# A change to a kernel

A Trainium2 kernel in raw Bass. Each change is traced through the code before it is run; then its result is given, and at the end why.

## The inputs

The reference program's inputs, by name, type and shape:

~~~text
x: float32 [64, 32, 128]
ctx_2048: float32 [64, 257, 256]
L0_xattn_w_qkv: float32 [384, 128]
L0_xattn_w_proj: float32 [128, 128]
L0_xattn_b_proj: float32 [128]
L0_attn_time_maa_x: float32 [1, 1, 128]
L0_attn_time_maa_w: float32 [1, 1, 128]
L0_attn_time_maa_k: float32 [1, 1, 128]
L0_attn_time_maa_v: float32 [1, 1, 128]
L0_attn_time_maa_r: float32 [1, 1, 128]
L0_attn_time_maa_g: float32 [1, 1, 128]
L0_attn_time_maa_w1: float32 [128, 160]
L0_attn_time_maa_w2: float32 [5, 32, 128]
L0_attn_time_decay: float32 [1, 1, 128]
L0_attn_time_decay_w1: float32 [128, 64]
L0_attn_time_decay_w2: float32 [64, 128]
L0_attn_time_faaaa: float32 [16, 8]
L0_attn_W_r: float32 [128, 128]
L0_attn_W_k: float32 [128, 128]
L0_attn_W_v: float32 [128, 128]
L0_attn_W_g: float32 [128, 128]
L0_attn_W_o: float32 [128, 128]
L0_attn_ln_w: float32 [128]
L0_attn_ln_b: float32 [128]
L0_ffn_gate_w: float32 [128, 8]
L0_ffn_Wg: float32 [8, 128, 352]
L0_ffn_Wu: float32 [8, 128, 352]
L0_ffn_Wd: float32 [8, 352, 128]
L0_ffn_Sg: float32 [128, 176]
L0_ffn_Su: float32 [128, 176]
L0_ffn_Sd: float32 [176, 128]
~~~

## The kernel

This version passes the check below. Parts that the changes do not touch are left out, as marked.

~~~python
from contextlib import ExitStack
import concourse.bass as bass
from concourse import mybir
F32 = mybir.dt.float32
F32R = mybir.dt.float32r
ALU = mybir.AluOpType
ACT = mybir.ActivationFunctionType
AX = mybir.AxisListType
P = 128
C = 128
B = 64
N = 32
NT = B * N // P
BLK = 512
NB = B * N // BLK
TPB = BLK // P
SPB = BLK // N
H = 16
D = C // H
G = 4
HG = H // G
NCTX = 257
KC = 2
KEYS = NCTX + N
LN_EPS = 1e-5
GN_EPS = 1e-5 * 64
TM = 32
TD = 64
# ... lines 29 to 34 stand in the diff
TIME_W_DMAS = 20
FFN_W_DMAS = 10
def expert_chunks(width):
    n = -(-width // P)
    size = -(-width // (16 * n)) * 16
    return [(s, min(size, width - s)) for s in range(0, width, size)]
def perceiver_layer(nc, t, out):
# ... lines 42 to 44 left out
    with ExitStack() as whole:
        def sem(name):
            return whole.enter_context(nc.semaphore(name))
        def sb(name, shape, scope=whole):
            return scope.enter_context(nc.sbuf_tensor(name, shape, F32))
        psum = whole.enter_context(nc.psum_tensor("psum", [P, 8, BLK], F32))
        bank = [psum[:, i, :] for i in range(8)]
        x_res = sb("x_res", [P, NT, C])
        x_cen = sb("x_cen", [P, NT, C])
        x_sq = sb("x_sq", [P, NT, C])
        ln_T = sb("ln_T", [P, B * N])
        ln_sum = sb("ln_sum", [P, NT])
        ln_negmean = sb("ln_negmean", [P, NT])
        ln_sqsum = sb("ln_sqsum", [P, NT])
        ln_var = sb("ln_var", [P, NT])
        ln_rstd = sb("ln_rstd", [P, NT])
        minus_half = sb("minus_half", [P, NT])
        ones = sb("ones", [P, G])
        ident = sb("ident", [P, P])
# ... lines 64 to 70 left out
        decay_w1 = sb("decay_w1", [P, TD])
        decay_w2 = sb("decay_w2", [TD, C])
        w_time = sb("w_time", [P, 5, C])
        param_rows = sb("param_rows", [NPAR, C])
# ... lines 75 to 81 stand in the diff
        s_time_w_in = sem("s_time_w_in")
        s_ffn_w_in = sem("s_ffn_w_in")
        s_x_in = [sem(f"s_x_in{i}") for i in range(NB)]
# ... lines 85 to 89 left out
        s_ln_var = sem("s_ln_var")
        s_ln_rstd = sem("s_ln_rstd")
        s_ln_norm = sem("s_ln_norm")
        s_ln_turned = sem("s_ln_turned")
        s_ln_T = sem("s_ln_T")
        s_const = sem("s_const")
        def ln_vector(v, which, x_ready=None):
            at = NB * which
            def centre(n):
                tiles = slice(TPB * n, TPB * n + TPB)
# ... lines 100 to 108 left out
            def variance(n):
                tiles = slice(TPB * n, TPB * n + TPB)
# ... lines 111 to 129 left out
        def ln_scalar_square(act, which, blocks):
            for n in blocks:
                tiles = slice(TPB * n, TPB * n + TPB)
                act.wait_ge(s_ln_cen, NB * which + n + 1)
                nc.scalar.activation(x_sq[:, tiles, :], x_cen[:, tiles, :], ACT.Square).then_inc(s_ln_sq, 1)
# ... lines 135 to 138 left out
        def ln_gpsimd(pool, which):
            for n in range(NB):
                tiles = slice(TPB * n, TPB * n + TPB)
                pool.wait_ge(s_ln_var, NB * which + n + 1)
                nc.gpsimd.tensor_tensor(ln_rstd[:, tiles], ln_var[:, tiles], minus_half[:, tiles],
                                        ALU.pow).then_inc(s_ln_rstd, 1)
        def ln_tensor(pe, which, banks):
            for n in range(NB):
                pe.wait_ge(s_ln_norm, NB * which + n + 1)
                if n >= 2:
                    pe.wait_ge(s_ln_T, NB * which + n - 1)
                for k in range(TPB):
                    last = pe.transpose(bank[banks[n % 2]][:, P * k:P * k + P], x_cen[:, TPB * n + k, :], ident[:])
                last.then_inc(s_ln_turned, 1)
        with ExitStack() as scope:
# ... lines 154 to 213 left out
            S_BANK = [(0, 1), (2, 3)]
            PT_BANK = [4, 5]
            KEY_BANK = bank[6]
# ... lines 217 to 234 left out
            def _(sp):
# ... lines 236 to 253 left out
                sp.dma_start(mix_w2[:], mix_w2_rows[0:4 * TM, :]).then_inc(s_time_w_in, 16)
                sp.dma_start(mix_w2_last[:], mix_w2_rows[4 * TM:5 * TM, :]).then_inc(s_time_w_in, 16)
                sp.dma_start(decay_w1[:], t["L0_attn_time_decay_w1"]).then_inc(s_time_w_in, 16)
                sp.dma_start(decay_w2[:], t["L0_attn_time_decay_w2"]).then_inc(s_time_w_in, 16)
                for k, name in enumerate(["W_r", "W_k", "W_v", "W_g", "W_o"]):
                    sp.dma_start(w_time[:, k, :], t["L0_attn_" + name]).then_inc(s_time_w_in, 16)
                for k, name in enumerate(["time_maa_x", "time_maa_w", "time_maa_k", "time_maa_v", "time_maa_r",
                                          "time_maa_g", "time_decay"]):
                    sp.dma_start(param_rows[k:k + 1, :], t["L0_attn_" + name].rearrange("a b c -> (a b) c")).then_inc(s_time_w_in, 16)
                sp.dma_start(param_rows[PAR_BONUS:PAR_BONUS + 1, :],
                             t["L0_attn_time_faaaa"].rearrange("(a h) d -> a (h d)", a=1)).then_inc(s_time_w_in, 16)
                for k, name in ((PAR_LN_W, "ln_w"), (PAR_LN_B, "ln_b")):
                    sp.dma_start(param_rows[k:k + 1, :], t["L0_attn_" + name].rearrange("(a c) -> a c", a=1)).then_inc(s_time_w_in, 16)
                def expert_weights(turn):
                    if turn == 1:
                        sp.dma_start(w_gate[:], t["L0_ffn_Wg"].rearrange("e h i -> h e i")).then_inc(s_ffn_w_in, 16)
                    elif turn == 2:
# ... lines 271 to 277 stand in the diff
                        sp.dma_start(ws_gate[:], t["L0_ffn_Sg"]).then_inc(s_ffn_w_in, 16)
                        sp.dma_start(ws_up[:], t["L0_ffn_Su"]).then_inc(s_ffn_w_in, 16)
                        for k, (start, size) in enumerate(expert_chunks(IS)):
                            sp.dma_start(ws_down[0:size, k, :], t["L0_ffn_Sd"][start:start + size, :]).then_inc(s_ffn_w_in, 16)
# ... lines 282 to 286 left out
                with sp.Fori(TURNS_WITH_WEIGHTS + 1, B // NSLOT) as turn:
# ... lines 288 to 290 left out
            def _(pool):
# ... lines 292 to 302 left out
                g.affine_select(out=ident[:], in_=ident[:], compare_op=ALU.not_equal, fill=1.0, base=0,
                                pattern=[[-1, P]], channel_multiplier=1)
                g.affine_select(out=head_of[:], in_=head_of[:], compare_op=ALU.is_ge, fill=0.0, base=0,
                                pattern=[[-D, H]], channel_multiplier=1)
                link(g.affine_select(out=quad_of[:], in_=quad_of[:], compare_op=ALU.is_ge, fill=0.0, base=0,
                                     pattern=[[-N, G]], channel_multiplier=1))
                g.affine_select(out=head_of[:], in_=head_of[:], compare_op=ALU.is_ge, fill=0.0, base=D - 1,
                                pattern=[[D, H]], channel_multiplier=-1)
# ... lines 311 to 355 left out
                def step(b, u):
                    if not first(b, 1):
                        pack_own(b - 1, (u + 1) % 2)
                    if not (isinstance(b, int) and b == B - 1):
                        ready_q(b + 1, (u + 1) % 2)
                    ready_v(b, u, u % 2)
                    if not first(b, 1):
                        spread(b - 1, (u + 1) % 2)
# ... lines 364 to 403 left out
                def step(b, u):
                    par = u % 2
                    keys_out(b, (u + 1) % 2, (u + 1) % 2, not first(b, 1),
                             not (isinstance(b, int) and b == B - 1))
                    for h in range(2):
                        act.wait_ge(s_max, 2 * b + (h + 1))
                        if h == 0 and not first(b, 2):
                            act.wait_ge(s_pT, 2 * b - 2)
                            act.wait_ge(s_probs_own, b - 1)
                            act.wait_ge(s_inv, b - 1)
                        for k in range(2):
                            gr = 2 * h + k
                            last = nc.scalar.activation(probs[:, par, gr, :], bank[S_BANK[h][k]][:, 0:KEYS], ACT.Exp,
                                                        bias=neg_max[:, par, gr:gr + 1],
                                                        accum_out=row_sum[:, par, gr:gr + 1])
                        last.then_inc(s_exp, 1)
# ... lines 420 to 585 left out
        w_split = {(name, part): whole.enter_context(nc.sbuf_tensor(f"{name}_{part}", shape, F32R))
                   for name, shape in (("gate", [P, E, I]), ("up", [P, E, I]), ("shared_gate", [P, IS]), ("shared_up", [P, IS]))
                   for part in ("high", "low")}
        s_w_high = sem("s_w_high")
        s_w_low = sem("s_w_low")
        def weight_parts(name, e):
            routed, shared = {"gate": (w_gate, ws_gate), "up": (w_up, ws_up)}[name]
            if e < E:
                return routed[:, e, :], w_split[name, "high"][:, e, :], w_split[name, "low"][:, e, :]
            return shared[:], w_split["shared_" + name, "high"][:], w_split["shared_" + name, "low"][:]
        splits = [(name, e) for e in range(E + 1) for name in ("gate", "up")]
        with ExitStack() as scope:
            def tile(name, shape):
                return sb(name, shape, scope)
# ... lines 600 to 613 left out
            key = tile("key", [P, 2, BLK])
            value = tile("value", [P, BLK])
            gate = tile("gate", [P, 2, BLK])
# ... lines 617 to 638 left out
            PROD, Y, POST = (4, 5), bank[6], bank[7]
# ... lines 640 to 871 left out
            def _(v):
                ln_vector(v, 1)
                v.wait_ge(s_params, 1)
                for s in order:
# ... lines 876 to 933 left out
                    elif s[0] == "mean":
# ... lines 935 to 939 left out
                        nc.vector.tensor_tensor(y_cen[:], y_sum[:], POST, ALU.subtract).then_inc(s_y_cen, 1)
                    elif s[0] in ("inverse0", "inverse1"):
                        half = int(s[0][-1])
                        part = slice(BLK // 2 * half, BLK // 2 * (half + 1))
# ... lines 944 to 946 left out
                        nc.vector.reciprocal(y_rstd[:, part], y_std[:, part]).then_inc(s_y_rstd, 1)
                    elif s[0] == "norm":
# ... lines 949 to 951 left out
                        nc.vector.tensor_tensor(y_norm[:], y_cen[:], y_rstd[:], ALU.mult).then_inc(s_y_norm, 1)
                    elif s[0] == "output":
                        v.wait_ge(s_out, n + 1)
# ... lines 955 to 1033 stand in the diff
                for n in range(NB):
                    if n == 1:
# ... lines 1036 to 1096 stand in the diff
                done = [0]
                def step(ins):
                    done[0] += 1
                    ins.then_inc(s_top, 1)
                    v.wait_ge(s_top, done[0])
# ... lines 1102 to 1156 stand in the diff
        'L0_attn_time_decay', 'L0_attn_time_decay_w1', 'L0_attn_time_decay_w2', 'L0_attn_time_faaaa',
        'L0_attn_W_r', 'L0_attn_W_k', 'L0_attn_W_v', 'L0_attn_W_g', 'L0_attn_W_o',
        'L0_attn_ln_w', 'L0_attn_ln_b', 'L0_ffn_gate_w', 'L0_ffn_Wg', 'L0_ffn_Wu', 'L0_ffn_Wd',
        'L0_ffn_Sg', 'L0_ffn_Su', 'L0_ffn_Sd']
def kernel(**inputs):
# ... lines 1162 to 1167 left out
    for name in _INS:
        a = _np.ascontiguousarray(inputs[name])
        arrays[f"in_{name}"] = a
        handles[name] = nc.dram_tensor(f"in_{name}", a.shape, _mybir.dt.from_np(a.dtype), kind="ExternalInput").ap()
    out = nc.dram_tensor("out_0", (B, N, C), F32, kind="ExternalOutput").ap()
# ... lines 1173 to 1175 left out
~~~

## The check

Each version is built for the chip and then run in the instruction-level simulator with its race detector on. The run must end, and the outputs must be finite and agree with the reference within bounds. A version can fail by a data race, a semaphore race, a deadlock, NaN or inf, wrong values, a read of memory that it has not written, or a refusal by the build. The simulator fills memory that was never written with NaN and refuses most reads of bytes that still belong to an earlier tile.

## Change 1, to the kernel above

~~~diff
--- before.py
+++ after.py
@@ -29,6 +29,11 @@
 E = 8
 I = 352
 IS = 176
+TOP = 2
+TOKENS = B * N
+SLOTS = P
+NTILE = (TOP * TOKENS + E * (SLOTS - 1)) // SLOTS
+DROW = 384
 PAR_X, PAR_W, PAR_K, PAR_V, PAR_R, PAR_G, PAR_DECAY, PAR_BONUS, PAR_LN_W, PAR_LN_B = range(10)
 NPAR = 10
 W_R, W_K, W_V, W_G, W_O = range(5)
@@ -75,7 +80,7 @@
         gate_w = sb("gate_w", [P, E])
         w_gate = sb("w_gate", [P, E, I])
         w_up = sb("w_up", [P, E, I])
-        w_down = sb("w_down", [P, E, len(expert_chunks(I)), C])
+        w_down = sb("w_down", [P, E * DROW])
         ws_gate = sb("ws_gate", [P, IS])
         ws_up = sb("ws_up", [P, IS])
         ws_down = sb("ws_down", [P, len(expert_chunks(IS)), C])
@@ -271,7 +276,7 @@
                         sp.dma_start(w_up[:], t["L0_ffn_Wu"].rearrange("e h i -> h e i")).then_inc(s_ffn_w_in, 16)
                     elif turn == 3:
                         for k, (start, size) in enumerate(expert_chunks(I)):
-                            sp.dma_start(w_down[0:size, :, k, :],
+                            sp.dma_start(w_down[:].rearrange("p (e k c) -> p e k c", e=E, c=C)[0:size, :, k, :],
                                          t["L0_ffn_Wd"][:, start:start + size, :].rearrange("e i c -> i e c")).then_inc(s_ffn_w_in, 16)
                     else:
                         sp.dma_start(gate_w[:], t["L0_ffn_gate_w"]).then_inc(s_ffn_w_in, 16)
@@ -955,79 +960,213 @@
                         tiles = slice(TPB * n, TPB * n + TPB)
                         nc.vector.tensor_tensor(x_res[:, tiles, :], x_res[:, tiles, :],
                                                 POST.rearrange("p (t c) -> p t c", c=C), ALU.add).then_inc(s_x2, 1)
+        w_flat = {key: w[:].rearrange("p e i -> p (e i)") for key, w in w_split.items() if key[0] in ("gate", "up")}
+        x_rows = nc.dram_tensor("x_rows", (TOKENS, C), F32, kind="Internal").ap()
+        y_rows = nc.dram_tensor("y_rows", (1 + TOP * TOKENS + NTILE * SLOTS, C), F32, kind="Internal").ap()
+        x_rows_tiles = x_rows.rearrange("(t p) c -> p t c", p=P)
+        y_rows_tiles = y_rows[1:1 + TOP * TOKENS, :].rearrange("(m t p) c -> p m t c", p=P, m=TOP)
         with ExitStack() as scope:
-            def tile(name, shape):
-                return sb(name, shape, scope)
-            logits = tile("logits", [P, NT, E])
+            def tile(name, shape, dtype=F32):
+                return scope.enter_context(nc.sbuf_tensor(name, shape, dtype))
+            NTK = TOP * NT
+            CHUNK = 8
+            NCHUNK = NTK // CHUNK
+            NXS = 8
+            NYS = 4
+            LEAD = 7
+            GROUP = 8
+            PIECES = expert_chunks(IS)
+            NPIECE = len(PIECES) * NB
+            DOWN = expert_chunks(I)
             rank = tile("rank", [P, E])
+            segment = tile("segment", [P, E, NT])
+            ahead = tile("ahead", [P, P])
+            all_ones = tile("all_ones", [P, P])
+            row_no = tile("row_no", [P, P])
+            tile_no = tile("tile_no", [P, NTILE])
+            tile_no_e = tile("tile_no_e", [1, NTILE, E])
+            token_no = tile("token_no", [P, NTK])
+            spare_row = tile("spare_row", [P, NTILE])
             best = tile("best", [P, NT])
             is_best = tile("is_best", [P, NT, E])
             best_rank = tile("best_rank", [P, NT])
-            first_hot = tile("first_hot", [P, NT, E])
+            hot = tile("hot", [P, TOP, NT, E])
             others = tile("others", [P, NT, E])
             second = tile("second", [P, NT])
             is_second = tile("is_second", [P, NT, E])
             second_rank = tile("second_rank", [P, NT])
-            second_hot = tile("second_hot", [P, NT, E])
             gap = tile("gap", [P, NT])
             gap_exp = tile("gap_exp", [P, NT])
             gap_den = tile("gap_den", [P, NT])
-            prob_first = tile("prob_first", [P, NT])
-            prob_second = tile("prob_second", [P, NT])
-            share_first = tile("share_first", [P, NT, E])
-            share_second = tile("share_second", [P, NT, E])
-            combine = tile("combine", [P, NT, E])
-            silu = tile("silu", [P, 2, BLK])
-            hidden = tile("hidden", [P, 2, len(expert_chunks(I)), BLK])
-            x_high = scope.enter_context(nc.sbuf_tensor("x_high", [P, B * N], F32R))
-            x_low = scope.enter_context(nc.sbuf_tensor("x_low", [P, B * N], F32R))
+            prob = tile("prob", [P, TOP, NT])
+            reach = tile("reach", [P, E, NT])
+            padded = tile("padded", [P, E], mybir.dt.int32)
+            tiles_of = tile("tiles_of", [P, E], mybir.dt.int32)
+            tiles_end = tile("tiles_end", [P, E])
+            base = tile("base", [P, E])
+            place = tile("place", [P, NT, E])
+            chosen = tile("chosen", [P, TOP, NT, E])
+            slot_no = tile("slot_no", [P, NTK], mybir.dt.int32)
+            slot_tile = tile("slot_tile", [P, NTK], mybir.dt.int32)
+            slot_row = tile("slot_row", [P, NTK], mybir.dt.int32)
+            tile_past = tile("tile_past", [1, NTILE, E])
+            tile_expert = tile("tile_expert", [1, NTILE])
+            tile_owner = tile("tile_owner", [1, 40], mybir.dt.int32)
+            row_hot = tile("row_hot", [P, NTK, P])
+            tile_hot, tile_token = [w_gate[:].rearrange("p e i -> p (e i)")[:, NTK * NTILE * k:NTK * NTILE * (k + 1)]
+                                    .rearrange("p (k t) -> p k t", t=NTILE) for k in range(2)]
+            is_spare = tile("is_spare", [P, NTILE])
+            spare_dest = tile("spare_dest", [P, NTILE])
+            token_int = tile("token_int", [P, NTILE], mybir.dt.int32)
+            source_row = tile("source_row", [P, NTILE], mybir.dt.int32)
+            dest_row = tile("dest_row", [P, NTILE], mybir.dt.uint32)
+            x_high = tile("x_high", [P, TOKENS], F32R)
+            x_low = tile("x_low", [P, TOKENS], F32R)
+            sh_silu = tile("sh_silu", [P, 2, BLK])
+            sh_up = tile("sh_up", [P, 2, BLK])
+            sh_hidden = tile("sh_hidden", [P, 2, len(PIECES), BLK])
+            sh_out = tile("sh_out", [P, 2, BLK])
+            xs = tile("xs", [P, NXS, C])
+            xs_high = tile("xs_high", [P, 2, P], F32R)
+            xs_low = tile("xs_low", [P, 2, P], F32R)
+            ex_silu = tile("ex_silu", [P, 2, I])
+            ex_hidden = tile("ex_hidden", [P, 2, I])
+            ex_hidden_T = tile("ex_hidden_T", [P, 2, len(DOWN) * P])
+            ys = tile("ys", [P, NYS, C])
+            y_in = row_hot[:].rearrange("p (n m t) c -> p n m t c", n=NB, m=TOP)
+            s_consts = sem("s_consts")
+            s_rows_out = sem("s_rows_out")
             s_x_high = sem("s_x_high")
             s_x_low = sem("s_x_low")
             s_logits = sem("s_logits")
-            s_logits_out = sem("s_logits_out")
-            s_rank = sem("s_rank")
             s_top = sem("s_top")
             s_gap_exp = sem("s_gap_exp")
-            s_up = sem("s_up")
-            s_silu = sem("s_silu")
-            s_hidden_done = sem("s_hidden_done")
-            s_down = sem("s_down")
-            s_acc = sem("s_acc")
+            s_counts = sem("s_counts")
+            s_one_hot = sem("s_one_hot")
+            s_tile_token = sem("s_tile_token")
+            s_inverse = sem("s_inverse")
+            s_sh_gate = sem("s_sh_gate")
+            s_sh_up = sem("s_sh_up")
+            s_sh_silu = sem("s_sh_silu")
+            s_sh_up_out = sem("s_sh_up_out")
+            s_sh_hidden = sem("s_sh_hidden")
+            s_sh_down = sem("s_sh_down")
+            s_sh_out = sem("s_sh_out")
+            s_sh_added = sem("s_sh_added")
+            s_xs = [sem(f"s_xs{i}") for i in range(NXS)]
+            s_ys = [sem(f"s_ys{i}") for i in range(NYS)]
+            s_xs_turned = sem("s_xs_turned")
+            s_xs_high = sem("s_xs_high")
+            s_xs_low = sem("s_xs_low")
+            s_ex_gate = sem("s_ex_gate")
+            s_ex_up = sem("s_ex_up")
+            s_ex_silu = sem("s_ex_silu")
+            s_ex_hidden = sem("s_ex_hidden")
+            s_ex_turned = sem("s_ex_turned")
+            s_ex_hidden_T = sem("s_ex_hidden_T")
+            s_ex_down = sem("s_ex_down")
+            s_ex_out = sem("s_ex_out")
+            s_y_in = [sem(f"s_y_in{n}") for n in range(NB)]
+            s_y_first = sem("s_y_first")
+            s_final = sem("s_final")
             s_stored = sem("s_stored")
-            GATE_BANK, UP_BANK, DOWN_BANK = (0, 1), (2, 3), (4, 5)
-            experts = [(e, expert_chunks(I)) for e in range(E)] + [(E, expert_chunks(IS))]
-            NEX = len(experts)
-            pieces = [(e, k, start, size) for e, chunks in experts for k, (start, size) in enumerate(chunks)]
-            NPIECE = len(pieces)
-            assert NPIECE % 2 == 0
-            last_piece = {e: q for q, (e, _, _, _) in enumerate(pieces)}
-            TOP_GAP = 9
-            def over_blocks(eng, body):
-                body(0)
-                with eng.Fori(1, NB) as n:
-                    body(n)
-            def later(n, q):
-                return q >= 2 or not isinstance(n, int)
+            LN_BANK = (6, 7)
+            SH_GATE, SH_UP, SH_DOWN = (0, 1), (2, 3), (4, 5)
+            LOGITS = bank[6][:, 0:NT * E].rearrange("p (t e) -> p t e", e=E)
+            BEFORE = bank[7][:, 0:NT * E].rearrange("p (t e) -> p t e", e=E)
+            TOTAL = bank[7][:, NT * E:2 * NT * E]
+            INVERSE = bank[6][:, 0:NTILE]
+            XT_BANK, G_BANK, U_BANK, HT_BANK, Y_BANK = (0, 1), (2, 3), (4, 5), bank[6], bank[7]
+            TOP_SECOND_HOT, TOP_GAP, TOP_PLACED, TOP_COLS, TOP_ROWS, TOP_PROB = 11, 12, 22, 25, 30, 33
             block = scope.enter_context(nc.Block())
             @block.sync
             def _(sp):
                 for n in range(NB):
-                    sp.wait_ge(s_acc, NEX * (n + 1))
                     tiles = slice(TPB * n, TPB * n + TPB)
+                    sp.wait_ge(s_ln_norm, NB * 2 + n + 1)
+                    sp.dma_start(x_rows_tiles[:, tiles, :], x_cen[:, tiles, :]).then_inc(s_rows_out, 16)
+                for i in range(NYS):
+                    sp.wait_ge(s_ys[i], 16 * len(range(i, NTILE, NYS)))
+                for n in range(NB):
+                    tiles = slice(TPB * n, TPB * n + TPB)
+                    sp.dma_start(y_in[:, n, 0], y_rows_tiles[:, 0, tiles, :]).then_inc(s_y_in[n], 16)
+                    sp.dma_start(y_in[:, n, 1], y_rows_tiles[:, 1, tiles, :]).then_inc(s_y_in[n], 16)
+                for n in range(NB):
+                    tiles = slice(TPB * n, TPB * n + TPB)
+                    sp.wait_ge(s_final, n + 1)
                     sp.dma_start(out_tiles[:, tiles, :], x_res[:, tiles, :]).then_inc(s_stored, 16)
                 sp.wait_ge(s_stored, 16 * NB)
             @block.gpsimd
             def _(pool):
-                for e in range(E):
-                    last = nc.gpsimd.memset(rank[:, e:e + 1], float(E - e))
-                last.then_inc(s_rank, 1)
-                ln_gpsimd(pool, 2)
-                for n in range(NB):
+                g = nc.gpsimd
+                def rstd(n):
+                    tiles = slice(TPB * n, TPB * n + TPB)
+                    pool.wait_ge(s_ln_var, NB * 2 + n + 1)
+                    g.tensor_tensor(ln_rstd[:, tiles], ln_var[:, tiles], minus_half[:, tiles], ALU.pow).then_inc(s_ln_rstd, 1)
+                def low_part(n):
                     cols = slice(BLK * n, BLK * n + BLK)
                     pool.wait_ge(s_ln_T, 2 * NB + n + 1)
                     pool.wait_ge(s_x_high, n + 1)
-                    nc.gpsimd.tensor_tensor(x_low[:, cols], ln_T[:, cols], x_high[:, cols].bitcast(F32),
-                                            ALU.subtract).then_inc(s_x_low, 1)
+                    g.tensor_tensor(x_low[:, cols], ln_T[:, cols], x_high[:, cols].bitcast(F32), ALU.subtract).then_inc(s_x_low, 1)
+                def shared_hidden(n):
+                    if n >= 2:
+                        pool.wait_ge(s_sh_down, n - 1)
+                    for k, (start, size) in enumerate(PIECES):
+                        q = len(PIECES) * n + k
+                        pool.wait_ge(s_sh_silu, q + 1)
+                        pool.wait_ge(s_sh_up_out, q + 1)
+                        g.tensor_tensor(sh_hidden[0:size, n % 2, k, :], sh_silu[0:size, q % 2, :], sh_up[0:size, q % 2, :],
+                                        ALU.mult).then_inc(s_sh_hidden, 1)
+                def shared_add(n):
+                    tiles = slice(TPB * n, TPB * n + TPB)
+                    pool.wait_ge(s_sh_out, n + 1)
+                    g.tensor_tensor(x_res[:, tiles, :], x_res[:, tiles, :],
+                                    sh_out[:, n % 2, :].rearrange("p (t c) -> p t c", c=C), ALU.add).then_inc(s_sh_added, 1)
+                for e in range(E):
+                    g.memset(rank[:, e:e + 1], float(E - e))
+                g.memset(segment[:], 1.0)
+                g.memset(all_ones[:], 1.0)
+                g.memset(ahead[:], -1.0)
+                g.iota(row_no[:], [[1, P]], 0, 0, allow_small_or_imprecise_dtypes=True)
+                g.iota(tile_no[:], [[1, NTILE]], 0, 0, allow_small_or_imprecise_dtypes=True)
+                g.iota(tile_no_e[:], [[1, NTILE], [0, E]], 0, 0, allow_small_or_imprecise_dtypes=True)
+                g.iota(token_no[:], [[P, NTK]], 1, 1, allow_small_or_imprecise_dtypes=True)
+                g.iota(spare_row[:], [[SLOTS, NTILE]], 1 + TOP * TOKENS, 1, allow_small_or_imprecise_dtypes=True).then_inc(s_consts, 1)
+                pool.wait_ge(s_consts, 1)
+                g.memset(segment[:, :, 0:1], 0.0)
+                g.affine_select(out=ahead[:], in_=ahead[:], compare_op=ALU.is_ge, fill=0.0, base=0,
+                                pattern=[[-1, P]], channel_multiplier=1).then_inc(s_consts, 1)
+                rstd(0)
+                rstd(1)
+                low_part(0)
+                rstd(2)
+                low_part(1)
+                rstd(3)
+                low_part(2)
+                shared_hidden(0)
+                low_part(3)
+                for n in range(1, NB):
+                    shared_hidden(n)
+                def gather(i):
+                    slot = i % NXS
+                    if i >= NXS:
+                        pool.wait_ge(s_xs_turned, i - NXS + 1)
+                    g.indirect_dma_start(xs[:, slot, :], None, x_rows,
+                                         bass.IndirectOffsetOnAxis(ap=source_row[:, i:i + 1].bitcast(mybir.dt.uint32), axis=0)).then_inc(s_xs[slot], 16)
+                def scatter(i):
+                    slot = i % NYS
+                    pool.wait_ge(s_ex_out, i + 1)
+                    g.indirect_dma_start(y_rows, bass.IndirectOffsetOnAxis(ap=dest_row[:, i:i + 1], axis=0),
+                                         ys[:, slot, :], None).then_inc(s_ys[slot], 16)
+                pool.wait_ge(s_rows_out, 16 * NB)
+                pool.wait_ge(s_top, TOP_ROWS)
+                for i in range(NTILE + LEAD):
+                    if i < NTILE:
+                        gather(i)
+                    if 0 < i <= NB:
+                        shared_add(i - 1)
+                    if i >= LEAD:
+                        scatter(i - LEAD)
             @block.scalar
             def _(act):
                 ln_scalar_square(act, 2, range(NB - 1))
@@ -1036,61 +1175,179 @@
                         ln_scalar_square(act, 2, [NB - 1])
                     cols = slice(BLK * n, BLK * n + BLK)
                     act.wait_ge(s_ln_turned, NB * 2 + n + 1)
-                    nc.scalar.copy(x_high[:, cols], bank[(6, 7)[n % 2]][:]).then_inc(s_x_high, 1)
-                    nc.scalar.copy(ln_T[:, cols], bank[(6, 7)[n % 2]][:]).then_inc(s_ln_T, 1)
-                act.wait_ge(s_logits, 1)
-                nc.scalar.copy(logits[:].rearrange("p t e -> p (t e)"), bank[6][:, 0:NT * E]).then_inc(s_logits_out, 1)
-                act.wait_ge(s_top, TOP_GAP)
-                nc.scalar.activation(gap_exp[:], gap[:], ACT.Exp).then_inc(s_gap_exp, 1)
-                def body(n):
-                    for q, (e, k, start, size) in enumerate(pieces):
-                        act.wait_ge(s_up, NPIECE * n + (q + 1))
-                        if later(n, q):
-                            act.wait_ge(s_hidden_done, NPIECE * n + (q - 1))
-                        nc.scalar.activation(silu[0:size, q % 2, :], bank[GATE_BANK[q % 2]][0:size], ACT.Silu).then_inc(s_silu, 1)
-                over_blocks(act, body)
+                    nc.scalar.copy(x_high[:, cols], bank[LN_BANK[n % 2]][:]).then_inc(s_x_high, 1)
+                    nc.scalar.copy(ln_T[:, cols], bank[LN_BANK[n % 2]][:]).then_inc(s_ln_T, 1)
+                def shared_parts(n):
+                    for k, (start, size) in enumerate(PIECES):
+                        q = len(PIECES) * n + k
+                        if q >= 2:
+                            act.wait_ge(s_sh_hidden, q - 1)
+                        act.wait_ge(s_sh_gate, q + 1)
+                        nc.scalar.activation(sh_silu[0:size, q % 2, :], bank[SH_GATE[q % 2]][0:size], ACT.Silu).then_inc(s_sh_silu, 1)
+                        act.wait_ge(s_sh_up, q + 1)
+                        nc.scalar.copy(sh_up[0:size, q % 2, :], bank[SH_UP[q % 2]][0:size]).then_inc(s_sh_up_out, 1)
+                def shared_out(n):
+                    act.wait_ge(s_sh_down, n + 1)
+                    if n >= 2:
+                        act.wait_ge(s_sh_added, n - 1)
+                    nc.scalar.copy(sh_out[:, n % 2, :], bank[SH_DOWN[n % 2]][:]).then_inc(s_sh_out, 1)
+                for n in range(NB):
+                    shared_parts(n)
+                    if n == 2:
+                        shared_out(0)
+                        shared_out(1)
+                def high_part(i):
+                    act.wait_ge(s_xs_turned, i + 1)
+                    if i >= 2:
+                        act.wait_ge(s_ex_up, i - 1)
+                    nc.scalar.copy(xs_high[:, i % 2, :], bank[XT_BANK[i % 2]][:, 0:P]).then_inc(s_xs_high, 1)
+                def silu(i):
+                    act.wait_ge(s_ex_gate, i + 1)
+                    if i >= 2:
+                        act.wait_ge(s_ex_hidden, i - 1)
+                    nc.scalar.activation(ex_silu[:, i % 2, :], bank[G_BANK[i % 2]][:, 0:I], ACT.Silu).then_inc(s_ex_silu, 1)
+                def hidden_T(i):
+                    act.wait_ge(s_ex_turned, i + 1)
+                    if i >= 2:
+                        act.wait_ge(s_ex_down, i - 1)
+                    nc.scalar.copy(ex_hidden_T[:, i % 2, 0:2 * P], HT_BANK[:, 0:2 * P])
+                    nc.scalar.copy(ex_hidden_T[0:DOWN[2][1], i % 2, 2 * P:3 * P],
+                                   HT_BANK[0:DOWN[2][1], 2 * P:3 * P]).then_inc(s_ex_hidden_T, 1)
+                high_part(0)
+                shared_out(2)
+                shared_out(3)
+                for i in range(NTILE + 1):
+                    if i + 1 < NTILE:
+                        high_part(i + 1)
+                    if i < NTILE:
+                        silu(i)
+                    if i:
+                        hidden_T(i - 1)
+                    if i == 1:
+                        act.wait_ge(s_top, TOP_GAP)
+                        nc.scalar.activation(gap_exp[:], gap[:], ACT.Exp).then_inc(s_gap_exp, 1)
             @block.tensor
             def _(pe):
-                ln_tensor(pe, 2, (6, 7))
-                pe.wait_ge(s_ln_T, 3 * NB)
-                for k in range(NT):
-                    last = pe.matmul(bank[6][:, E * k:E * k + E], ln_T[:, P * k:P * k + P], gate_w[:], start=True, stop=True)
-                last.then_inc(s_logits, 1)
                 pe.wait_ge(s_ffn_w_in, 16 * FFN_W_DMAS)
-                pe.wait_ge(s_x_high, NB)
-                pe.wait_ge(s_x_low, NB)
                 pe.wait_ge(s_w_high, len(splits))
                 pe.wait_ge(s_w_low, len(splits))
-                def split_product(out, name, e, start, size, n):
-                    exact, high, low = weight_parts(name, e)
-                    cols = bass.ds(n * BLK, BLK)
+                def turn_rows(n):
+                    pe.wait_ge(s_ln_norm, NB * 2 + n + 1)
+                    if n >= 2:
+                        pe.wait_ge(s_ln_T, NB * 2 + n - 1)
+                    for k in range(TPB):
+                        last = pe.transpose(bank[LN_BANK[n % 2]][:, P * k:P * k + P], x_cen[:, TPB * n + k, :], ident[:])
+                    last.then_inc(s_ln_turned, 1)
+                def shared_product(out, name, start, size, n):
+                    _, high, low = weight_parts(name, E)
+                    cols = slice(BLK * n, BLK * n + BLK)
                     pe.matmul(out, high[:, start:start + size], x_high[:, cols], start=True, stop=False)
                     pe.matmul(out, high[:, start:start + size], x_low[:, cols], start=False, stop=False)
                     return pe.matmul(out, low[:, start:start + size], x_high[:, cols], start=False, stop=True)
-                def down(n, e, chunks):
-                    pe.wait_ge(s_hidden_done, NPIECE * n + (last_piece[e] + 1))
-                    if later(n, e):
-                        pe.wait_ge(s_acc, NEX * n + (e - 1))
+                def shared_up(n):
+                    pe.wait_ge(s_x_low, n + 1)
+                    for k, (start, size) in enumerate(PIECES):
+                        q = len(PIECES) * n + k
+                        if q >= 2:
+                            pe.wait_ge(s_sh_silu, q - 1)
+                        shared_product(bank[SH_GATE[q % 2]][0:size], "gate", start, size, n).then_inc(s_sh_gate, 1)
+                        if q >= 2:
+                            pe.wait_ge(s_sh_up_out, q - 1)
+                        shared_product(bank[SH_UP[q % 2]][0:size], "up", start, size, n).then_inc(s_sh_up, 1)
+                def shared_down(n):
+                    pe.wait_ge(s_sh_hidden, len(PIECES) * (n + 1))
+                    if n >= 2:
+                        pe.wait_ge(s_sh_out, n - 1)
                     for k in range(TPB):
-                        for c, (start, size) in enumerate(chunks):
-                            w = w_down[0:size, e, c, :] if e < E else ws_down[0:size, c, :]
-                            last = pe.matmul(bank[DOWN_BANK[e % 2]][:, C * k:C * k + C],
-                                             hidden[0:size, e % 2, c, P * k:P * k + P], w,
-                                             start=(c == 0), stop=(c == len(chunks) - 1))
-                    last.then_inc(s_down, 1)
-                def body(n):
-                    for e, chunks in experts:
-                        for q, (e_, k, start, size) in enumerate(pieces):
-                            if e_ != e:
-                                continue
-                            if later(n, q):
-                                pe.wait_ge(s_hidden_done, NPIECE * n + (q - 1))
-                            split_product(bank[GATE_BANK[q % 2]][0:size], "gate", e, start, size, n)
-                            split_product(bank[UP_BANK[q % 2]][0:size], "up", e, start, size, n).then_inc(s_up, 1)
-                        if e:
-                            down(n, *experts[e - 1])
-                    down(n, *experts[-1])
-                over_blocks(pe, body)
+                        for c, (start, size) in enumerate(PIECES):
+                            last = pe.matmul(bank[SH_DOWN[n % 2]][:, C * k:C * k + C], sh_hidden[0:size, n % 2, c, P * k:P * k + P],
+                                             ws_down[0:size, c, :], start=(c == 0), stop=(c == len(PIECES) - 1))
+                    last.then_inc(s_sh_down, 1)
+                turn_rows(0)
+                turn_rows(1)
+                shared_up(0)
+                turn_rows(2)
+                shared_up(1)
+                turn_rows(3)
+                pe.wait_ge(s_ln_T, 3 * NB)
+                for k in range(NT):
+                    last = pe.matmul(LOGITS[:, k, :], ln_T[:, P * k:P * k + P], gate_w[:], start=True, stop=True)
+                last.then_inc(s_logits, 1)
+                shared_up(2)
+                shared_down(0)
+                shared_down(1)
+                pe.wait_ge(s_consts, 2)
+                pe.wait_ge(s_top, TOP_SECOND_HOT)
+                for m in range(TOP):
+                    pe.matmul(BEFORE.rearrange("p t e -> p (t e)"), ahead[:], hot[:, m].rearrange("p t e -> p (t e)"),
+                              start=(m == 0), stop=(m == TOP - 1))
+                for m in range(TOP):
+                    last = pe.matmul(TOTAL, all_ones[:], hot[:, m].rearrange("p t e -> p e t"),
+                                     start=(m == 0), stop=(m == TOP - 1))
+                last.then_inc(s_counts, 1)
+                shared_up(3)
+                shared_down(2)
+                for c in range(NCHUNK):
+                    pe.wait_ge(s_one_hot, 2 * c + 2)
+                    pe.wait_ge(s_tile_token, c + 1)
+                    for k in range(CHUNK * c, CHUNK * c + CHUNK):
+                        last = pe.matmul(INVERSE, row_hot[:, k, :], tile_token[:, k, :], start=(k == 0), stop=(k == NTK - 1))
+                last.then_inc(s_inverse, 1)
+                shared_down(3)
+                def owners(first):
+                    return nc.values_load_multi_w_load_instructions(
+                        tile_owner[0:1, first:first + GROUP], engines=(mybir.EngineType.PE,), min_val=0, max_val=E - 1,
+                        skip_runtime_bounds_check_because="a sum of at most E - 1 ones, clamped")[1]
+                def turn_slots(i):
+                    pe.wait_ge(s_xs[i % NXS], 16 * (i // NXS + 1))
+                    if i >= 2:
+                        pe.wait_ge(s_xs_low, i - 1)
+                    pe.transpose(bank[XT_BANK[i % 2]][:, 0:P], xs[:, i % NXS, :], ident[:]).then_inc(s_xs_turned, 1)
+                def expert_product(out, name, i, col):
+                    cols = bass.ds(col, I)
+                    pe.matmul(out, xs_high[:, i % 2, :], w_flat[name, "high"][:, cols], start=True, stop=False)
+                    pe.matmul(out, xs_high[:, i % 2, :], w_flat[name, "low"][:, cols], start=False, stop=False)
+                    return pe.matmul(out, xs_low[:, i % 2, :], w_flat[name, "high"][:, cols], start=False, stop=True)
+                def expert_up(i, col):
+                    pe.wait_ge(s_xs_low, i + 1)
+                    if i >= 2:
+                        pe.wait_ge(s_ex_silu, i - 1)
+                    expert_product(bank[G_BANK[i % 2]][:, 0:I], "gate", i, col).then_inc(s_ex_gate, 1)
+                    if i >= 2:
+                        pe.wait_ge(s_ex_hidden, i - 1)
+                    expert_product(bank[U_BANK[i % 2]][:, 0:I], "up", i, col).then_inc(s_ex_up, 1)
+                def turn_hidden(i):
+                    pe.wait_ge(s_ex_hidden, i + 1)
+                    if i:
+                        pe.wait_ge(s_ex_hidden_T, i)
+                    for c, (start, size) in enumerate(DOWN):
+                        last = pe.transpose(HT_BANK[0:size, P * c:P * c + P], ex_hidden[:, i % 2, start:start + size], ident[:])
+                    last.then_inc(s_ex_turned, 1)
+                def expert_down(i, col):
+                    pe.wait_ge(s_ex_hidden_T, i + 1)
+                    if i:
+                        pe.wait_ge(s_ex_out, i)
+                    for c, (start, size) in enumerate(DOWN):
+                        last = pe.matmul(Y_BANK[:, 0:C], ex_hidden_T[0:size, i % 2, P * c:P * c + P],
+                                         w_down[0:size, bass.ds(col + C * c, C)], start=(c == 0), stop=(c == len(DOWN) - 1))
+                    last.then_inc(s_ex_down, 1)
+                pe.wait_ge(s_top, TOP_COLS)
+                pe.wait_ge(s_sh_added, NB - 2)
+                turn_slots(0)
+                owner = []
+                for i in range(NTILE + 2):
+                    if i % GROUP == 0 and i < NTILE:
+                        owner += owners(i)
+                    if i + 1 < NTILE:
+                        turn_slots(i + 1)
+                    if i < NTILE:
+                        if i == 0:
+                            pe.wait_ge(s_sh_out, NB)
+                        expert_up(i, owner[i] * I)
+                    if 0 < i <= NTILE:
+                        turn_hidden(i - 1)
+                    if i >= 2:
+                        expert_down(i - 2, owner[i - 2] * DROW)
             @block.vector
             def _(v):
                 ln_vector(v, 2)
@@ -1102,55 +1359,107 @@
                 def over_experts(a):
                     return a[:].unsqueeze(2).broadcast_to([P, NT, E])
                 ranks = rank[:].unsqueeze(1).broadcast_to([P, NT, E])
-                v.wait_ge(s_logits_out, 1)
-                v.wait_ge(s_rank, 1)
-                step(nc.vector.tensor_reduce(best[:], logits[:], AX.X, ALU.max))
-                step(nc.vector.tensor_tensor(is_best[:], logits[:], over_experts(best), ALU.is_equal))
+                v.wait_ge(s_consts, 2)
+                v.wait_ge(s_logits, 1)
+                step(nc.vector.tensor_reduce(best[:], LOGITS, AX.X, ALU.max))
+                step(nc.vector.tensor_tensor(is_best[:], LOGITS, over_experts(best), ALU.is_equal))
                 step(nc.vector.tensor_tensor(is_best[:], is_best[:], ranks, ALU.mult))
                 step(nc.vector.tensor_reduce(best_rank[:], is_best[:], AX.X, ALU.max))
-                step(nc.vector.tensor_tensor(first_hot[:], is_best[:], over_experts(best_rank), ALU.is_equal))
-                step(nc.vector.scalar_tensor_tensor(others[:], first_hot[:], -3e38, logits[:], ALU.mult, ALU.add))
+                step(nc.vector.tensor_tensor(hot[:, 0], is_best[:], over_experts(best_rank), ALU.is_equal))
+                step(nc.vector.scalar_tensor_tensor(others[:], hot[:, 0], -3e38, LOGITS, ALU.mult, ALU.add))
                 step(nc.vector.tensor_reduce(second[:], others[:], AX.X, ALU.max))
                 step(nc.vector.tensor_tensor(is_second[:], others[:], over_experts(second), ALU.is_equal))
-                step(nc.vector.tensor_tensor(gap[:], second[:], best[:], ALU.subtract))
                 step(nc.vector.tensor_tensor(is_second[:], is_second[:], ranks, ALU.mult))
                 step(nc.vector.tensor_reduce(second_rank[:], is_second[:], AX.X, ALU.max))
-                step(nc.vector.tensor_tensor(second_hot[:], is_second[:], over_experts(second_rank), ALU.is_equal))
-                v.wait_ge(s_gap_exp, 1)
-                step(nc.vector.tensor_scalar(gap_den[:], gap_exp[:], 1.0, None, ALU.add))
-                step(nc.vector.reciprocal(prob_first[:], gap_den[:]))
-                step(nc.vector.tensor_tensor(prob_second[:], gap_exp[:], prob_first[:], ALU.mult))
-                step(nc.vector.tensor_tensor(share_first[:], first_hot[:], over_experts(prob_first), ALU.mult))
-                step(nc.vector.tensor_tensor(share_second[:], second_hot[:], over_experts(prob_second), ALU.mult))
-                step(nc.vector.tensor_tensor(combine[:], share_first[:], share_second[:], ALU.add))
-                def accumulate(n, e):
-                    v.wait_ge(s_down, NEX * n + (e + 1))
-                    if not (isinstance(n, int) and e == 0):
-                        v.wait_ge(s_acc, NEX * n + e)
-                    out_bank = bank[DOWN_BANK[e % 2]]
-                    if e < E:
-                        for k in range(TPB):
-                            row = x_res[:, bass.ds(n * TPB + k, 1), :].rearrange("p a c -> p (a c)")
-                            share = combine[:, bass.ds(n * TPB + k, 1), e:e + 1].rearrange("p a e -> p (a e)")
-                            last = nc.vector.scalar_tensor_tensor(row, out_bank[:, C * k:C * k + C], share, row, ALU.mult, ALU.add)
-                    else:
-                        rows = x_res[:, bass.ds(n * TPB, TPB), :]
-                        last = nc.vector.tensor_tensor(rows, out_bank.rearrange("p (t c) -> p t c", c=C), rows, ALU.add)
-                    last.then_inc(s_acc, 1)
-                def body(n):
-                    for e, chunks in experts:
-                        for q, (e_, k, start, size) in enumerate(pieces):
-                            if e_ != e:
-                                continue
-                            v.wait_ge(s_silu, NPIECE * n + (q + 1))
-                            if k == 0 and later(n, e):
-                                v.wait_ge(s_down, NEX * n + (e - 1))
-                            nc.vector.tensor_tensor(hidden[0:size, e % 2, k, :], silu[0:size, q % 2, :],
-                                                    bank[UP_BANK[q % 2]][0:size], ALU.mult).then_inc(s_hidden_done, 1)
-                        if e:
-                            accumulate(n, e - 1)
-                    accumulate(n, E)
-                over_blocks(v, body)
+                step(nc.vector.tensor_tensor(hot[:, 1], is_second[:], over_experts(second_rank), ALU.is_equal))
+                assert done[0] == TOP_SECOND_HOT
+                step(nc.vector.tensor_tensor(gap[:], second[:], best[:], ALU.subtract))
+                assert done[0] == TOP_GAP
+                v.wait_ge(s_counts, 1)
+                step(nc.vector.tensor_tensor_scan(reach[:].rearrange("p e t -> p (e t)"), segment[:].rearrange("p e t -> p (e t)"),
+                                                  TOTAL, 0.0, ALU.mult, ALU.add))
+                step(nc.vector.tensor_scalar(padded[:], reach[:, :, NT - 1], float(SLOTS - 1), None, ALU.add))
+                step(nc.vector.tensor_scalar(tiles_of[:], padded[:], 7, None, ALU.arith_shift_right))
+                step(nc.vector.tensor_tensor_scan(tiles_end[:], all_ones[:, 0:E], tiles_of[:], 0.0, ALU.mult, ALU.add))
+                step(nc.vector.tensor_tensor(base[:], tiles_end[:], tiles_of[:], ALU.subtract))
+                step(nc.vector.scalar_tensor_tensor(place[:], base[:].unsqueeze(1).broadcast_to([P, NT, E]), float(SLOTS),
+                                                    reach[:].rearrange("p e t -> p t e"), ALU.mult, ALU.add))
+                step(nc.vector.tensor_tensor(place[:], place[:], BEFORE, ALU.add))
+                step(nc.vector.tensor_tensor(chosen[:], hot[:], place[:].unsqueeze(1).broadcast_to([P, TOP, NT, E]), ALU.mult))
+                step(nc.vector.tensor_reduce(slot_no[:], chosen[:].rearrange("p m t e -> p (m t) e"), AX.X, ALU.max))
+                nc.vector.tensor_scalar(slot_row[:], slot_no[:], SLOTS - 1, None, ALU.bitwise_and)
+                step(nc.vector.tensor_scalar(slot_tile[:], slot_no[:], 7, None, ALU.arith_shift_right))
+                assert done[0] == TOP_PLACED
+                for c in range(NCHUNK):
+                    k = slice(CHUNK * c, CHUNK * c + CHUNK)
+                    nc.vector.tensor_tensor(tile_hot[:, k, :], tile_no[:].unsqueeze(1).broadcast_to([P, CHUNK, NTILE]),
+                                            slot_tile[:, k].unsqueeze(2).broadcast_to([P, CHUNK, NTILE]),
+                                            ALU.is_equal).then_inc(s_one_hot, 1)
+                    nc.vector.tensor_tensor(row_hot[:, k, :], row_no[:].unsqueeze(1).broadcast_to([P, CHUNK, P]),
+                                            slot_row[:, k].unsqueeze(2).broadcast_to([P, CHUNK, P]),
+                                            ALU.is_equal).then_inc(s_one_hot, 1)
+                    v.wait_ge(s_one_hot, 2 * c + 1)
+                    nc.vector.tensor_tensor(tile_token[:, k, :], tile_hot[:, k, :],
+                                            token_no[:, k].unsqueeze(2).broadcast_to([P, CHUNK, NTILE]),
+                                            ALU.mult).then_inc(s_tile_token, 1)
+                step(nc.vector.tensor_tensor(tile_past[:], tiles_end[0:1, :].unsqueeze(1).broadcast_to([1, NTILE, E]),
+                                             tile_no_e[:], ALU.is_le))
+                step(nc.vector.tensor_reduce(tile_expert[:], tile_past[:], AX.X, ALU.add))
+                step(nc.vector.tensor_scalar(tile_owner[:, 0:NTILE], tile_expert[:], float(E - 1), None, ALU.min))
+                assert done[0] == TOP_COLS
+                v.wait_ge(s_inverse, 1)
+                step(nc.vector.tensor_scalar(token_int[:], INVERSE, -1.0, None, ALU.add))
+                step(nc.vector.tensor_scalar(source_row[:], token_int[:], TOKENS - 1, None, ALU.bitwise_and))
+                step(nc.vector.tensor_scalar(is_spare[:], INVERSE, 0.0, None, ALU.is_equal))
+                step(nc.vector.tensor_tensor(spare_dest[:], is_spare[:], spare_row[:], ALU.mult))
+                step(nc.vector.tensor_tensor(dest_row[:], spare_dest[:], INVERSE, ALU.add))
+                assert done[0] == TOP_ROWS
+                def low_part(i):
+                    v.wait_ge(s_xs_high, i + 1)
+                    if i >= 2:
+                        v.wait_ge(s_ex_up, i - 1)
+                    nc.vector.tensor_tensor(xs_low[:, i % 2, :], bank[XT_BANK[i % 2]][:, 0:P], xs_high[:, i % 2, :].bitcast(F32),
+                                            ALU.subtract).then_inc(s_xs_low, 1)
+                def hidden(i):
+                    v.wait_ge(s_ex_silu, i + 1)
+                    v.wait_ge(s_ex_up, i + 1)
+                    if i >= 2:
+                        v.wait_ge(s_ex_turned, i - 1)
+                    nc.vector.tensor_tensor(ex_hidden[:, i % 2, :], ex_silu[:, i % 2, :], bank[U_BANK[i % 2]][:, 0:I],
+                                            ALU.mult).then_inc(s_ex_hidden, 1)
+                def down_out(i):
+                    v.wait_ge(s_ex_down, i + 1)
+                    if i >= NYS:
+                        v.wait_ge(s_ys[i % NYS], 16 * (i // NYS))
+                    nc.vector.tensor_copy(ys[:, i % NYS, :], Y_BANK[:, 0:C]).then_inc(s_ex_out, 1)
+                low_part(0)
+                for i in range(NTILE + 2):
+                    if i + 1 < NTILE:
+                        low_part(i + 1)
+                    if i < NTILE:
+                        hidden(i)
+                    if i >= 2:
+                        down_out(i - 2)
+                    if i == 3:
+                        v.wait_ge(s_gap_exp, 1)
+                        step(nc.vector.tensor_scalar(gap_den[:], gap_exp[:], 1.0, None, ALU.add))
+                        step(nc.vector.reciprocal(prob[:, 0], gap_den[:]))
+                        step(nc.vector.tensor_tensor(prob[:, 1], gap_exp[:], prob[:, 0], ALU.mult))
+                        assert done[0] == TOP_PROB
+                v.wait_ge(s_sh_added, NB)
+                for n in range(NB):
+                    v.wait_ge(s_y_in[n], 32)
+                    for k in range(TPB):
+                        row = x_res[:, TPB * n + k, :]
+                        last = nc.vector.scalar_tensor_tensor(row, y_in[:, n, 0, k, :], prob[:, 0, TPB * n + k:TPB * n + k + 1],
+                                                              row, ALU.mult, ALU.add)
+                    last.then_inc(s_y_first, 1)
+                    v.wait_ge(s_y_first, n + 1)
+                    for k in range(TPB):
+                        row = x_res[:, TPB * n + k, :]
+                        last = nc.vector.scalar_tensor_tensor(row, y_in[:, n, 1, k, :], prob[:, 1, TPB * n + k:TPB * n + k + 1],
+                                                              row, ALU.mult, ALU.add)
+                    last.then_inc(s_final, 1)
 _INS = ['x', 'ctx_2048', 'L0_xattn_w_qkv', 'L0_xattn_w_proj', 'L0_xattn_b_proj',
         'L0_attn_time_maa_x', 'L0_attn_time_maa_w', 'L0_attn_time_maa_k', 'L0_attn_time_maa_v',
         'L0_attn_time_maa_r', 'L0_attn_time_maa_g', 'L0_attn_time_maa_w1', 'L0_attn_time_maa_w2',
~~~

### Trace

1. Hunks in order.
- Constants: TOP, TOKENS = 2048, SLOTS = 128, NTILE = (4096 + 1016)//128 = 39, DROW = 384.
- `w_down` becomes flat [P, 3072]. Its load goes through a rearranged view.
- Last scope, allocations: new tiles, two Internal DRAM tensors, new semaphores, new bank names (LN 6/7; SH_GATE 0/1; SH_UP 2/3; SH_DOWN 4/5; XT, G, U pairs; HT bank 6, Y bank 7).
- sync: stores `x_cen` rows, reads back `y_in`, stores the output.
- gpsimd: constants, rstd, low parts, shared hidden, gathers and scatters.
- scalar: LN copies, shared silu and up copies, expert silu, hidden_T.
- tensor: turns interleaved with the shared products, counts, inverse, expert loop.
- vector: routing, one-hot tiles, expert products, final sums.

2. `w_down`. The old row is 8*3*128 = 3072 floats and the new one is 8*384 = 3072. Chunks of 352: n = 3, size = 8*16 = 128, giving 128, 128, 96. The (e k c) view matches `owner*DROW + C*c`. The size is the same and the addressing agrees.

3. Space. The printed outer tensors come to about 122,700 bytes per partition: four 8192 buffers, `w_gate` and `w_up` 22,528, `w_down` 12,288, splits 47,872, and smaller ones. The scope adds 81,952: `row_hot` 16,384, `x_high` and `x_low` 16,384, sh tiles 20,480, xs and ex tiles and ys 16,896, small ones 11,808. That makes about 204,600 of about 212,800 usable bytes. Lines 64 to 70 are left out, so the total cannot be closed. No refusal can be shown.

4. Scratch in `w_gate`. Two pieces of 32*39 = 1248 floats need 2496, and `w_gate` has 2816. Could the splitting still read it? Vector writes `tile_hot` after `v.wait_ge(s_logits, 1)`, and PE reaches that increment only after `s_w_high`, `s_w_low` and `s_ffn_w_in` in full. Ordered.

5. Operand rules. The vector ops on LOGITS, TOTAL, BEFORE and INVERSE each take one PSUM input, as the Trainium skill's PSUM page demands. The Pool ops use `sh_silu`, `sh_up`, `sh_out` and `x_res`, all in SBUF. The gathers use SBUF offsets. Nothing here touches PSUM from Pool.

6. Start of the tensor queue, run by hand. Order: `turn_rows(0)`, `turn_rows(1)`, `shared_up(0)`, `turn_rows(2)`, `shared_up(1)`, `turn_rows(3)`. `s_ln_turned` stands at 8 from the first two layer norms (the `NB * which` offsets), and each `turn_rows` adds 1.
- `turn_rows(0)`, `turn_rows(1)`: count 10. ACT copies blocks 0 and 1: `s_x_high` = 2, `s_ln_T` = 10.
- `shared_up(0)`: waits `s_x_low` >= 1. Pool runs rstd 0, rstd 1, then `low_part(0)`, which needs `s_ln_T` >= 9 and `s_x_high` >= 1. Met. q = 0, 1 have no bank wait.
- `turn_rows(2)`: waits `s_ln_T` >= 9, met. Count 11. ACT copies block 2: `s_ln_T` = 11.
- `shared_up(1)`: waits `s_x_low` >= 2. Pool's `rstd(2)` and `low_part(1)` give it. PIECES: 176 gives n = 2, size = 6*16 = 96, so pieces of 96 and 80, and q = 2 first. The line `if q >= 2: pe.wait_ge(s_sh_silu, q - 1)` asks for `s_sh_silu` >= 1.

7. Who gives `s_sh_silu`? Its only increment is the Silu activation in ACT's `shared_parts`. Is that called inside the layer-norm copy loop? The copy loop ends with the `ln_T` copy; `def shared_parts(n):` stands at the outer indentation, and the calls come in a later `for n in range(NB): shared_parts(n)`. So ACT must first finish copy n = 3, whose line is `act.wait_ge(s_ln_turned, NB * 2 + n + 1)`, that is 12.

8. The count is 11 at that moment. The twelfth comes from `turn_rows(3)`, which is behind `shared_up(1)` in PE's queue. PE waits for ACT's first silu, and ACT waits for PE's fourth turn. Could another source fill either one? `s_sh_silu` is a new semaphore with one incrementing line. `s_ln_turned` is raised only by the turns, and the third layer norm has only these four. Could PE's reordering help? The TensorE page lets LDWEIGHTS be pulled ahead, while matmuls stay in program order, and a transpose behind a blocked semaphore wait is not issued. The cycle is closed.

9. Do the others break it? Pool runs `rstd(3)` and `low_part(2)`, then stops in `shared_hidden(0)` at `s_sh_silu` >= 1. Vector finishes the layer norm and waits for `s_logits`, which is after `turn_rows(3)`. Sync has its `s_ln_norm` counts, stores `x_rows`, then waits on `s_ys`. No engine can raise either semaphore.

10. Remaining places, briefly.
- `tile_owner` is [1, 40], written in 0:39, and `owners(32)` loads columns 32 to 39. Column 39 has no writer: a read of unwritten bytes, its value unused. It comes after the logits, past the stall.
- XT bank 0 after SH_GATE: `shared_down(3)` waits `s_sh_hidden` >= 8, which follows ACT's last silu. Ordered.
- U banks 4/5 after SH_DOWN: `pe.wait_ge(s_sh_out, NB)` closes it.
- `y_in` over `row_hot`: sync waits for all scatters, which follow `s_inverse` through `source_row`. Ordered.
- INVERSE spans all 32 matmuls in bank 6 with a single start at k = 0, and no other group opens there meanwhile.

11. Weighing. The PE/ACT cycle holds on every schedule, since both waits are fixed by program order, and it is met before the routing begins. The unwritten column 39 would be a later fault and is never reached. No build refusal or earlier race appears in the printed lines. The forecast is a deadlock: PE at `s_sh_silu` >= 1 in `shared_up(1)`, ACT at `s_ln_turned` >= 12.

Verdict before the run: it deadlocks (chance of passing: 3 in 100).

### Result

The version deadlocked.

~~~text
DeadlockException: Deadlock detected!
simulate(): machine quiescent with 48 timeline(s) still parked — deadlock:
  core 0 I-3502: parked on SemWait { wait: SyncWait { sync_type: semaphore, id: 223, ant_name: Some("s_ys0"), wait_mode: sem_ge_imm, wait_value: Some(160), wait_reg: None }, receive_overhead_ns: 0 }
  core 0 I-3560: parked on SemWait { wait: SyncWait { sync_type: semaphore, id: 209, ant_name: Some("s_sh_silu"), wait_mode: sem_ge_imm, wait_value: Some(1), wait_reg: None }, receive_overhead_ns: 8 }
  core 0 I-3922: parked on SemWait { wait: SyncWait { sync_type: semaphore, id: 114, ant_name: Some("s_ln_turned"), wait_mode: sem_ge_imm, wait_value: Some(12), wait_reg: None }, receive_overhead_ns: 8 }
  core 0 I-4394: parked on SemWait { wait: SyncWait { sync_type: semaphore, id: 209, ant_name: Some("s_sh_silu"), wait_mode: sem_ge_imm, wait_value: Some(1), wait_reg: None }, receive_overhead_ns: 29 }
[cut]
~~~

## Trying a fix

Steps 6 to 8 found it: I-3560, at `s_sh_silu` 1, fits `shared_up(1)`, and I-3922, at `s_ln_turned` 12, needs `turn_rows(3)` behind it. The repair issues that turn first. The unwritten column 39 of step 10 gets a writer too. The printed message is cut.

~~~diff
--- before.py
+++ after.py
@@ -1127,4 +1127,5 @@
                 g.memset(segment[:], 1.0)
                 g.memset(all_ones[:], 1.0)
+                g.memset(tile_owner[:], 0)
                 g.memset(ahead[:], -1.0)
                 g.iota(row_no[:], [[1, P]], 0, 0, allow_small_or_imprecise_dtypes=True)
@@ -1268,6 +1269,6 @@
                 shared_up(0)
                 turn_rows(2)
+                turn_rows(3)
                 shared_up(1)
-                turn_rows(3)
                 pe.wait_ge(s_ln_T, 3 * NB)
                 for k in range(NT):
~~~

`turn_rows(3)` needs `s_ln_T` 10 and `s_ln_norm` 12, and neither depends on `shared_up(1)`. ACT then finishes its copies and reaches its first Silu. The memset precedes the `s_consts` increments, for which Vector waits before writing `tile_owner`. No buffer is added, and a walk through the later counts closes. The routing, dynamic columns and indirect transfers run for the first time, so a hidden fault remains possible. Chance of passing: 77 in 100.

The patched version passed the check.

The run confirms that the patched version ends with correct values; it was not run on a chip. The reorder cures the cycle and gives up `shared_up(1)` ahead of the fourth turn. By the printed waits, `shared_parts(0)` before the third copy would also serve; that was not run. That `s_ln_norm` reaches 12 without `shared_up(1)` rests partly on left-out lines of `ln_vector`; the passing run bears it out. The memset was not tested alone. "I-3560, at `s_sh_silu` 1, fits `shared_up(1)`" is likely false: numbers rise by block, so I-4394 is likely the tensor wait and I-3560 Pool's `shared_hidden(0)`.

## Why change 1 failed

The deciding rule comes from the code: each queue meets its waits in program order, so two queues that each wait for an increment behind the other's wait, with no other source for either, never go on. Before the change, `ln_tensor` issued all four turns before any product, so no turn stood behind a wait for Silu. A chip would hang too. The TensorE page lets only LDWEIGHTS be pulled ahead and keeps matmuls in program order.

The trace in hindsight. Steps 6 to 8 decided it, and the parked waits show exactly the two awaited values; the counts of 11 and 0 come from the code. Recounting 39 tiles, pieces of 96 and 80 and the 2496 scratch floats agrees with the trace.

Step 9's claims about sync and Pool fit the message. Step 3 left its space total open because of left-out lines; this version reached simulation, which settles that it fits.

Step 10's column 39 of `tile_owner`, read by `owners(32)`, was not reached in the failing run. The patched version writes it beforehand, so no run shows whether the check would have refused the read.

To carry over. When work of a new stage is interleaved into one queue, write out the partner queue's order for the same blocks and check that each wait's increment does not stand behind a wait for something later in the first queue.
